# A change to a kernel

A Trainium2 kernel in raw Bass. Each change is traced through the code before it is run; then its result is given, and at the end why.

## The inputs

From the reference program:

~~~python
kernel_name = 'mk_gnn_ffn_d2_gnn_r8_4d6b20'
~~~

The reference program's inputs, by name, type and shape:

~~~text
x: float32 [1250, 512]
src: int32 [21250]
dst: int32 [21250]
L0_gnn_W: float32 [512, 512]
L0_gnn_b: float32 [512]
L0_gnn_gamma: float32 [512]
L0_gnn_beta: float32 [512]
L0_ffn_Wq: float32 [512, 1024]
L0_ffn_bq: float32 [1024]
L0_ffn_keys: float32 [8, 2, 256, 64]
L0_ffn_w_down: float32 [65536, 512]
L0_ffn_w_up: float32 [65536, 512]
L1_gnn_W: float32 [512, 512]
L1_gnn_b: float32 [512]
L1_ffn_W: float32 [8, 512, 512]
~~~

## The kernel

This version passes the check below. Parts that the changes do not touch are left out, as marked.

~~~python
from contextlib import ExitStack
import numpy as np
import concourse.bass as bass
from concourse import mybir
F32 = mybir.dt.float32
F16 = mybir.dt.float16
I32 = mybir.dt.int32
U32 = mybir.dt.uint32
ALU = mybir.AluOpType
ACT = mybir.ActivationFunctionType
AX = mybir.AxisListType
P = 128
N = 1250
D = 512
E = 21250
NT = -(-N // P)
NPAD = NT * P
LAST = N - (NT - 1) * P
FT = D // P
H = 8
NK = 256
HK = H * 8
EPS = 1e-5
BPS = 4
SPAN = BPS * P
NS = -(-E // SPAN)
TAIL = E - (NS - 1) * SPAN
NO_NODE = 4096
FAR = 1000.0
CHUNKS = [(0, 512), (512, 512), (1024, N - 1024)]
GS = 2
NG = HK // GS
RING = 8
DB = 4
BINS = 8
ROW = 2 * D + 1
ID0 = 2000.0
XR = 4
MOST = (NPAD + BINS * (P - 1)) // P
ROUNDS = -(-(MOST - XR // 2) // XR) + 1
FEWEST = -(-(NT - XR // 2) // XR) + 1
SLOTS = ROUNDS * XR
UNITS = [(f, c0, n) for f in range(FT) for c0, n in CHUNKS]
NU = len(UNITS)
Y_STATS, Y_NORM = -14, -11
HEADS = (-4, -3, -1, 0, 2, 3, 5, 6)
BEST, PLACE, CODES, MATCH, ROWS, INDEX, SOFTMAX = 8, 9, 10, 11, 12, 13, 15
Y_ROOT, Y_FLIP, Y_COPY = -13, -10, -9
QUERIES = (-9, -7, -5, -3)
Q_COPY = (-8, -6, -4, -2)
SCORES = (-6, -5, -3, -2, 0, 1, 3, 4)
EXPS = 12
LATE = 11
X_ADD, X_STATS, X_ROOT, X_NORM = 4, 5, 6, 7
UNIT_MM = [8 + 2 * u for u in range(NU)]
UNIT_ADD = [11 + 2 * u for u in range(NU)]
def at_search(i, g):
    return [(i + a, g - NG * (a - 1) - (LATE if i + a == 1 else 0)) for a in (1, 2) if i + a < NT]
class Net:
    pass
def lay_out(nc, ctx, k):
    def sb(name, cols, dt=F32, rows=P):
        return ctx.enter_context(nc.sbuf_tensor(name, [rows, cols], dt))
    k.AT = sb("AT", NT * NPAD)
    k.x = sb("x", NT * D)
    k.big = sb("big", 16 * 1024)
    k.qk = sb("qk", 4096 + 2048)
    k.outT = sb("outT", FT * NPAD)
    k.y = sb("y", 3 * D)
    k.yT = sb("yT", D)
    k.qT = sb("qT", H * P)
    k.gt = sb("gt", D)
    k.diag = sb("diag", DB * GS * P)
    k.b1 = k.qk[:, 0:D]
    k.h0 = k.big[:, 0:5120]
    k.ei = k.big[0:NS, 0:2 * SPAN].bitcast(I32)
    k.ef = k.big[0:NS, 2 * SPAN:4 * SPAN]
    k.aggT = k.big[:, 5120:10240]
    k.stage = k.big[:, 10240:12800]
    k.w0 = k.big[:, 12800:14848]
    k.dinvB = k.big[:, 14848:16128]
    k.zero = k.big[:, 2048:2304].bitcast(F16)
    k.tab = k.big[:, 3584:3584 + (BPS + 1) * NS]
    k.tabv = k.tab.rearrange("p (q c) -> p q c", c=BPS + 1)
    k.dstp = k.big[:, 4096:4096 + BPS * NS]
    k.now = k.big[:, 4096 + BPS * NS:4096 + BPS * NS + BPS + 1]
    k.dnow = k.big[:, 4096 + BPS * NS + 8:4096 + BPS * NS + 8 + BPS - 1]
    k.tile_iota = k.gt[:, 0:P // 2].bitcast(F16)
    k.iota = k.big[:, 4440:4440 + NPAD // 2].bitcast(F16)
    k.ones = k.big[:, 16128:16256]
    k.iotai = k.big[:, 5120:5120 + NPAD].bitcast(I32)
    oh = k.outT[:, 0:BPS * (NPAD + P) // 2].bitcast(F16)
    k.ohs = [oh[:, b * NPAD:(b + 1) * NPAD] for b in range(BPS)]
    k.ohd = [oh[:, BPS * NPAD + b * P:BPS * NPAD + (b + 1) * P] for b in range(BPS)]
    k.dg = k.outT[:, 0:NT * P]
    k.wq = k.qk[:, 0:4096]
    k.keys = k.qk[:, 4096:6144]
    k.h1 = k.gt
    k.agg1 = k.outT
    k.gtt = [k.gt, k.diag]
    k.w1 = [k.qT[:, 0:D], k.qT[:, D:2 * D], k.diag[:, 0:D], k.diag[:, D:2 * D]]
    k.zx = [k.AT[:, t * ROW:(t + 1) * ROW] for t in range(NT)]
    k.zxv = k.AT[:, 0:NT * ROW].rearrange("p (t c) -> p t c", c=ROW)
    k.upper = k.y[:, 0:P]
    k.ones1 = k.y[:, P:2 * P]
    k.xb = [k.x[:, r * NPAD:r * NPAD + ROW] for r in range(XR)]
    k.zT = [k.yT, k.gt]
    k.ident = sb("ident", P)
    k.eps = sb("eps", 1)
    k.thr = sb("thr", NT)
# ... lines 111 to 137 left out
    k.tst = sb("tst", 12)
    k.tmv = sb("tmv", 4)
    k.tsd = sb("tsd", 4)
    k.hco = sb("hco", 1)
    k.top = sb("top", 2 * HK)
    k.topi = sb("topi", 2 * HK, U32)
    k.topf = sb("topf", 2 * HK, F16)
    k.best = sb("best", HK)
    k.pos = sb("pos", HK, U32)
    k.posab = sb("posab", 2 * HK, U32)
    k.posf = sb("posf", 2 * HK, F16)
    k.iab = sb("iab", 2 * HK)
    k.pick = sb("pick", 2 * H * 64)
    k.all = k.pick[:, 0:H * 64]
    k.pickh = k.pick[:, 0:H * 64].bitcast(F16)
    k.idx = [sb(f"idx{b}", HK, I32) for b in range(2)]
    k.sm = sb("sm", HK)
    k.ex = k.sm
    k.ssum = sb("ssum", 2 * H)
    k.prob = sb("prob", 2 * HK)
    k.inner = sb("inner", HK)
    def piece(at, n):
        return k.pick[:, at:at + n]
    k.gtb = piece(0, NT * (BINS - 1))
    k.mem = piece(80, NT)
    k.sel = piece(96, NT * BINS)
    k.rank = piece(176, NT * BINS)
    k.cnt = piece(256, (NT + 1) * BINS)
    k.cmp = piece(344, BINS * NT)
    k.tiles = piece(424, BINS)
    k.base = piece(432, BINS)
    k.lt8 = piece(440, BINS * BINS)
    k.posn = piece(504, NT)
    k.binf = piece(520, SLOTS)
    k.cmps = piece(544, SLOTS * BINS)
    k.iotas = piece(704, SLOTS)
    k.iotasi = piece(724, SLOTS).bitcast(I32)
    k.bini = piece(744, SLOTS).bitcast(I32)
    k.posi = piece(764, NT).bitcast(I32)
    k.ids = piece(774, NT).bitcast(I32)
    k.oid = [piece(784 + r, 1).bitcast(I32) for r in range(XR)]
    k.used = piece(790, 1)
    k.less = piece(791, 1)
    k.begun = piece(792, ROUNDS)
    k.fullf = piece(802, 1)
    k.rounds = piece(804, 2).bitcast(I32)
    k.last_full = piece(806, 1).bitcast(I32)
    def ps(name, cols, dt=F32):
        return ctx.enter_context(nc.psum_tensor(name, [P, cols], dt))
    k.acc = [ps(f"acc{s}", 3 * 512) for s in range(2)]
    k.tr = [ps(f"tr{s}", 512) for s in range(2)]
    banks = [k.acc[s][:, b * 512:(b + 1) * 512] for s in range(2) for b in range(3)]
    k.TK = [k.tr[0][:, :], k.tr[1][:, :]]
    k.YT = banks[1]
    k.G = [banks[0], banks[1]]
    k.ZB = banks[0:2]
    k.RK = banks[4:6]
    k.Q = banks[1]
    k.S = [banks[2:4], banks[4:6]]
    k.O = [k.tr[0][:, :], k.tr[1][:, :]]
def program(nc, x_d, src_d, dst_d, w0t_d, par_d, wq_d, keys_d, wdu_d, w1_d, b1_d, we_d, out_d):
    k = Net()
    with ExitStack() as ctx:
        k.nc = nc
        lay_out(nc, ctx, k)
        def sem(name):
            return ctx.enter_context(nc.semaphore(name))
        k.s_seen = sem("s_seen")
        k.consts = sem("consts")
        k.stage_zero = sem("stage_zero")
        k.edges_pre = sem("edges_pre")
        k.xpad = sem("xpad")
        k.edges_in = sem("edges_in")
        k.x_in = sem("x_in")
        k.w_in = sem("w_in")
        k.par_in = sem("par_in")
        k.wq_in = sem("wq_in")
        k.keys_in = sem("keys_in")
        k.b1_in = sem("b1_in")
        k.finished = sem("finished")
        k.rounds_ready = sem("rounds_ready")
        k.xb_ready = sem("xb_ready")
        k.edge_f = sem("edge_f")
        k.ov_done = sem("ov_done")
        k.stats0 = sem("stats0")
        k.sd0_ready = sem("sd0_ready")
        k.edgeT_ready = sem("edgeT_ready")
        k.edgeT_done = sem("edgeT_done")
        k.lowT_ready = sem("lowT_ready")
        k.lh_ready = sem("lh_ready")
        k.row_ready = sem("row_ready")
        k.bounds_ready = sem("bounds_ready")
        k.oh_ready = sem("oh_ready")
        k.oh_used = sem("oh_used")
        k.ohd_ready = sem("ohd_ready")
        k.ohd_free = sem("ohd_free")
        k.acc_ready = sem("acc_ready")
        k.stage_ready = sem("stage_ready")
        k.trp_ready = sem("trp_ready")
        k.at_done = sem("at_done")
        k.degs_ready = sem("degs_ready")
        k.degsq_ready = sem("degsq_ready")
        k.dego_ready = sem("dego_ready")
        k.degosq_ready = sem("degosq_ready")
        k.h0_ready = sem("h0_ready")
        k.dg_ready = sem("dg_ready")
        k.dinvB_psum = sem("dinvB_psum")
        k.dinvB_ready = sem("dinvB_ready")
        k.agg_ready = sem("agg_ready")
        k.aggT_done = sem("aggT_done")
        k.out_ready = sem("out_ready")
        k.outT_done = sem("outT_done")
        k.bnvar_ready = sem("bnvar_ready")
        k.bnsd_ready = sem("bnsd_ready")
        k.bn_ready = sem("bn_ready")
        k.gelu_done = sem("gelu_done")
        k.ht_ready = sem("ht_ready")
        k.g_ready = sem("g_ready")
        k.g_used = sem("g_used")
        k.tk_ready = sem("tk_ready")
        k.x1_done = sem("x1_done")
        k.yvar_ready = sem("yvar_ready")
        k.ysd_ready = sem("ysd_ready")
        k.xvar_ready = sem("xvar_ready")
        k.xsd_ready = sem("xsd_ready")
        k.y_ready = sem("y_ready")
        k.yt_ready = sem("yt_ready")
        k.yT_done = sem("yT_done")
        k.q_ready = sem("q_ready")
        k.qT_done = sem("qT_done")
        k.s_ready = sem("s_ready")
        k.topk_done = sem("topk_done")
        k.idx_ready = sem("idx_ready")
        k.exp_in = sem("exp_in")
        k.exp_done = sem("exp_done")
        k.prob_ready = sem("prob_ready")
        k.inner_ready = sem("inner_ready")
        k.diag_ready = sem("diag_ready")
        k.grp_done = sem("grp_done")
        k.x2_done = sem("x2_done")
        k.g1_ready = sem("g1_ready")
        k.x3_done = sem("x3_done")
        k.var4_ready = sem("var4_ready")
        k.sd4_ready = sem("sd4_ready")
        k.z_ready = sem("z_ready")
        k.zt_ready = sem("zt_ready")
        k.zT_done = sem("zT_done")
        k.e_ready = sem("e_ready")
        k.w1_in = sem("w1_in")
        k.we_in = sem("we_in")
        k.cleared = sem("cleared")
        k.e_consts = sem("e_consts")
        k.ids_ready = sem("ids_ready")
        k.sel_ready = sem("sel_ready")
        k.rank_psum = sem("rank_psum")
        k.pos_ready = sem("pos_ready")
        k.sorted = sem("sorted")
        k.x4_done = sem("x4_done")
        k.x4_seen = sem("x4_seen")
        k.loaded = [sem(f"loaded{r}") for r in range(XR)]
        k.stored = [sem(f"stored{r}") for r in range(XR)]
        k.landed = [ctx.enter_context(nc.semaphore(f"landed{r}")) for r in range(RING)]
        k.x_d, k.src_d, k.dst_d, k.w0t_d, k.par_d, k.wq_d = x_d, src_d, dst_d, w0t_d, par_d, wq_d
        k.zs_d = nc.dram_tensor("sorted_rows", (SLOTS * P, ROW), F32).ap()
        k.keys_d, k.wdu_d, k.w1_d, k.b1_d, k.we_d, k.out_d = keys_d, wdu_d, w1_d, b1_d, we_d, out_d
        block = ctx.enter_context(nc.Block())
        @block.sync
        def _(sp):
            sync_program(sp, k)
        @block.gpsimd
        def _(pool):
            pool_program(pool, k)
        @block.scalar
        def _(act):
            act_program(act, k)
        @block.vector
        def _(dve):
            dve_program(dve, k)
        @block.tensor
        def _(pe):
            pe_program(pe, k)
def sync_program(sp, k):
# ... lines 320 to 340 left out
    sp.dma_start(k.keys, k.keys_d).then_inc(k.keys_in, 16)
    sp.wait_ge(k.grp_done, NT * NG + RING)
    sp.wait_ge(k.x2_done, NT)
    sp.dma_start(k.b1, k.b1_d.partition_broadcast(P)).then_inc(k.b1_in, 16)
# ... lines 345 to 356 left out
    def load(q, tiles):
        for r in range(tiles):
            sp.wait_ge(k.stored[r], q * 16)
            sp.dma_start(k.xb[r], k.zs_d[bass.ds(q * (XR * P) + r * P, P), :]).then_inc(k.loaded[r], 16)
# ... lines 361 to 367 left out
def pool_program(pool, k):
# ... lines 369 to 414 left out
    for i in range(NT):
        pool.wait_ge(k.idx_ready, i + 1)
        for g in range(NG):
            r = g % RING
            pool.wait_ge(k.grp_done, i * NG + g + 1)
            for s in range(GS):
                j = g * GS + s
# ... lines 422 to 449 left out
    def store(m, r):
        pool.wait_ge(k.x4_done, m + 3)
        pool.sem_inc(k.x4_seen, 1)
        pool.indirect_dma_start(out=k.out_d, out_offset=bass.IndirectOffsetOnAxis(ap=k.oid[r], axis=0),
                                in_=k.xb[r][:, D:2 * D], in_offset=None, bounds_check=N - 1,
                                oob_is_err=False).then_inc(k.stored[r], 16)
# ... lines 456 to 464 left out
def act_program(act, k):
    copy = ACT.Copy
    act.wait_ge(k.consts, 1)
    act.wait_ge(k.edgeT_ready, 1)
    by_step = "p (c q) -> p q c"
    act.activation(k.dstp.rearrange("p (q c) -> p q c", c=BPS),
                   k.tr[0][:, 0:BPS * NS].rearrange(by_step, c=BPS), copy)
    act.activation(k.tabv[:, :, BPS:BPS + 1],
                   k.tr[0][:, (BPS - 1) * NS:BPS * NS].unsqueeze(2), copy)
    act.activation(k.tabv[:, :, 0:BPS],
                   k.tr[1][:, 0:BPS * NS].rearrange(by_step, c=BPS), copy).then_inc(k.edgeT_done, 1)
    act.wait_ge(k.row_ready, 1)
    act.activation(k.row[:, :], k.tr[0][0:1, 0:3 * NT], copy).then_inc(k.lh_ready, 1)
    def count_rows(t, s):
        act.wait_ge(k.acc_ready, t + 1)
        act.wait_ge(k.trp_ready, t * 3 - 3)
        act.activation(k.stage[:, s * NPAD:s * NPAD + N], k.acc[s][:, 0:N], copy,
                       accum_out=k.degin[:, bass.ds(t, 1)]).then_inc(k.stage_ready, 1)
    def count_cols(t, s):
        at = k.AT[:, :].rearrange("p (j c) -> p j c", c=NPAD)
        for b, j0 in enumerate((0, 4, 8)):
            n = min(4, NT - j0)
            act.wait_ge(k.trp_ready, t * 3 + b + 1)
            act.activation(at[:, j0:j0 + n, bass.ds(t * P, P)],
                           k.tr[(s + b) % 2][:, 0:n * P].rearrange("p (j c) -> p j c", c=P),
                           copy).then_inc(k.at_done, 1)
    act.wait_ge(k.acc_ready, 1)
    act.wait_ge(k.cleared, 16 * -(-SLOTS * ROW // (2 * NPAD)))
    act.activation(k.stage[:, 0:N], k.acc[0][:, 0:N], copy, accum_out=k.degin[:, 0:1]).then_inc(k.stage_ready, 1)
    act.wait_ge(k.acc_ready, 2)
    act.activation(k.stage[:, NPAD:NPAD + N], k.acc[1][:, 0:N], copy,
                   accum_out=k.degin[:, 1:2]).then_inc(k.stage_ready, 1)
    count_cols(0, 0)
    with act.Fori(1, NT // 2) as h:
        count_rows(2 * h, 0)
        count_cols(2 * h - 1, 1)
        count_rows(2 * h + 1, 1)
        count_cols(2 * h, 0)
    count_cols(NT - 1, 1)
    act.wait_ge(k.stats0, 1)
    act.activation(k.rs[:, 0:NT], k.mv[:, NT:2 * NT], ACT.Sqrt, bias=k.eps[:, :]).then_inc(k.sd0_ready, 1)
    act.wait_ge(k.degs_ready, 1)
    act.activation(k.dsq[:, 0:2 * NT], k.deg[:, 0:2 * NT], ACT.Sqrt).then_inc(k.degsq_ready, 1)
    act.wait_ge(k.dinvB_psum, 1)
    act.activation(k.dinvB[:, 0:512], k.tr[0][:, :], copy)
    act.activation(k.dinvB[:, 512:1024], k.tr[1][:, :], copy).then_inc(k.dinvB_ready, 1)
    act.wait_ge(k.dinvB_psum, 2)
    act.activation(k.dinvB[:, 1024:NPAD], k.tr[0][:, 0:NPAD - 1024], copy).then_inc(k.dinvB_ready, 1)
    act.wait_ge(k.dego_ready, 1)
    act.activation(k.dsq[:, 2 * NT:3 * NT], k.deg[:, 2 * NT:3 * NT], ACT.Sqrt).then_inc(k.degosq_ready, 1)
    act.wait_ge(k.par_in, 16)
    for o in range(FT):
        act.wait_ge(k.out_ready, o + 1)
        act.activation(k.outT[:, o * NPAD:o * NPAD + N], k.acc[o % 2][:, 0:N], ACT.Identity,
                       bias=k.par[:, o:o + 1]).then_inc(k.outT_done, 1)
    act.wait_ge(k.bnvar_ready, 1)
    act.activation(k.bsd[:, :], k.bmv[:, FT:2 * FT], ACT.Sqrt, bias=k.eps[:, :]).then_inc(k.bnsd_ready, 1)
    act.wait_ge(k.bn_ready, 1)
    def gelu(i, par):
        if i > 1:
            act.wait_ge(k.tk_ready, i - 1)
        for o in range(FT):
            ins = act.activation(k.gtt[par][:, o * P:(o + 1) * P], k.outT[:, o * NPAD + i * P:o * NPAD + (i + 1) * P],
                                 ACT.Gelu, bias=k.bsc[:, FT + o:FT + o + 1], scale=k.bsc[:, o:o + 1])
        ins.then_inc(k.gelu_done, 1)
    def y_root(i):
        act.wait_ge(k.yvar_ready, i + 1)
        act.activation(k.tsd[:, 0:1], k.tmv[:, 2:3], ACT.Sqrt, bias=k.eps[:, :]).then_inc(k.ysd_ready, 1)
    def x_root(i):
        act.wait_ge(k.xvar_ready, i + 1)
        act.activation(k.tsd[:, 1:2], k.tmv[:, 3:4], ACT.Sqrt, bias=k.eps[:, :]).then_inc(k.xsd_ready, 1)
    def copy_yT(i):
        act.wait_ge(k.yt_ready, i + 1)
        act.activation(k.yT[:, :], k.YT, copy).then_inc(k.yT_done, 1)
    def copy_q(i, c):
        act.wait_ge(k.q_ready, 4 * i + c + 1)
        if c == 0:
            act.wait_ge(k.s_ready, i * H)
        for h in (2 * c, 2 * c + 1):
            act.activation(k.qT[:, h * P:(h + 1) * P], k.Q[:, (h % 4) * P:(h % 4 + 1) * P], ACT.Identity,
                           bias=k.par[:, 4 * FT + h:4 * FT + h + 1]).then_inc(k.qT_done, 1)
    def exps(i):
        act.wait_ge(k.exp_in, i + 1)
        act.activation(k.ex[:, :], k.sm[:, :], ACT.Exp).then_inc(k.exp_done, 1)
    def search_step(i, at):
        if at == Y_ROOT:
            y_root(i)
        if at == Y_COPY:
            copy_yT(i)
        if at in Q_COPY:
            copy_q(i, Q_COPY.index(at))
        if at == EXPS:
            exps(i)
    def tile(i):
        for g in range(NG):
            if i and g == X_ROOT:
                x_root(i - 1)
            for j, at in at_search(i, g):
                search_step(j, at)
            n = i * NG + g
            act.wait_ge(k.inner_ready, n + 1)
            act.wait_ge(k.grp_done, n + 1 - DB + RING)
            for s in range(GS):
                j = g * GS + s
                c = (n % DB) * GS + s
                ins = act.activation(k.diag[:, c * P:(c + 1) * P], k.ident[:, :], ACT.Relu,
                                     scale=k.inner[:, j:j + 1])
            ins.then_inc(k.diag_ready, 1)
    gelu(0, 0)
    for at in range(Y_ROOT, EXPS + 1):
        search_step(0, at)
    for i in range(1, NT):
        gelu(i, i % 2)
    for at in range(Y_ROOT, -LATE):
        search_step(1, at)
    for i in range(NT):
        tile(i)
    x_root(NT - 1)
    with act.Fori(0, NT) as t:
        act.wait_ge(k.var4_ready, t + 1)
        act.activation(k.rs[:, bass.ds(t, 1)], k.mv[:, bass.ds(t + NT, 1)], ACT.Sqrt,
                       bias=k.eps[:, :]).then_inc(k.sd4_ready, 1)
    def copy_zT(m, par):
        act.wait_ge(k.zt_ready, m + 1)
        act.activation(k.zT[par][:, :], k.ZB[par], copy).then_inc(k.zT_done, 1)
    act.wait_ge(k.rounds_ready, 1)
    rounds = act.value_load(k.rounds[0:1, 0:1], min_val=FEWEST, max_val=ROUNDS)
    full = act.value_load(k.rounds[0:1, 1:2], min_val=FEWEST - 1, max_val=ROUNDS - 1)
    with act.Fori(0, full) as q:
        for r in range(XR):
            copy_zT(q * XR + r, r % 2)
# ... lines 596 to 598 left out
def dve_program(dve, k):
    def stats(tile, t):
        dve.bn_stats(k.st[:, 6 * t:6 * t + 6], tile)
# ... lines 602 to 604 left out
    dve.tensor_reduce(k.mm[:, 0:1], k.ef[:, 0:SPAN], AX.X, ALU.min)
    dve.tensor_reduce(k.mm[:, 1:2], k.ef[:, 0:SPAN], AX.X, ALU.max)
    dve.wait_ge(k.consts, 1)
    dve.tensor_copy(k.iota, k.iotai)
# ... lines 609 to 621 left out
    dve.tensor_reduce(lo, k.acc[0][0:NT, 0:NS], AX.X, ALU.min)
    dve.tensor_reduce(hi, k.acc[0][0:NT, NS:2 * NS], AX.X, ALU.max)
    dve.drain()
    dve.tensor_scalar(pos, hi, 0.0, None, ALU.is_gt)
    dve.tensor_scalar(hi, hi, 1.0, None, ALU.max)
    dve.drain()
    dve.tensor_tensor(lo, lo, pos, ALU.mult)
# ... lines 629 to 661 left out
    dve.tensor_scalar(k.deg[:, 0:NT], k.degin[:, :], 1.0, None, ALU.add)
    dve.tensor_scalar(k.deg[:, NT:2 * NT], k.degin[:, :], 1.0, None, ALU.max)
    dve.drain().then_inc(k.degs_ready, 1)
    dve.wait_ge(k.sd0_ready, 1)
# ... lines 666 to 684 left out
    dve.drain()
    dve.tensor_scalar(k.deg[:, 2 * NT:3 * NT], k.degin[:, :], -1.0, 1.0, ALU.add, ALU.max)
    dve.drain().then_inc(k.dego_ready, 1)
    for t in range(NT):
        tile = k.x[:, t * D:(t + 1) * D]
        dve.tensor_scalar(tile, tile, k.pq[:, t:t + 1], k.pq[:, NT + t:NT + t + 1], ALU.mult, ALU.subtract)
    dve.wait_ge(k.degosq_ready, 1)
    dve.reciprocal(k.dri[:, 2 * NT:3 * NT], k.dsq[:, 2 * NT:3 * NT])
    dve.wait_ge(k.dinvB_ready, 2)
    for f in range(FT):
        dve.wait_ge(k.agg_ready, f + 1)
        dve.tensor_tensor(k.aggT[:, f * NPAD:f * NPAD + N], k.acc[f % 2][:, 0:N], k.dinvB[:, 0:N],
                          ALU.mult).then_inc(k.aggT_done, 1)
    dve.memset(k.outT[:, :].rearrange("p (o c) -> p o c", c=NPAD)[:, :, N:NPAD], 0.0)
    bmv = k.bmv[:, :].rearrange("p (c o) -> p o c", c=2)
    for o in range(FT):
        dve.wait_ge(k.outT_done, o + 1)
        for c, (c0, n) in enumerate(CHUNKS):
            dve.bn_stats(k.bst[:, (o * 3 + c) * 6:(o * 3 + c + 1) * 6], k.outT[:, o * NPAD + c0:o * NPAD + c0 + n])
        dve.drain()
        dve.bn_aggr(bmv[:, o, :], k.bst[:, o * 18:(o + 1) * 18])
    dve.drain().then_inc(k.bnvar_ready, 1)
    dve.wait_ge(k.bnsd_ready, 1)
    dve.reciprocal(k.bsd[:, :], k.bsd[:, :])
    dve.wait_ge(k.par_in, 16)
    dve.drain()
    dve.tensor_tensor(k.bsc[:, 0:FT], k.bsd[:, :], k.par[:, FT:2 * FT], ALU.mult)
    dve.drain()
    dve.tensor_tensor(k.bsc[:, FT:2 * FT], k.bsc[:, 0:FT], k.bmv[:, 0:FT], ALU.mult)
    dve.drain()
    dve.tensor_tensor(k.bsc[:, FT:2 * FT], k.par[:, 2 * FT:3 * FT], k.bsc[:, FT:2 * FT], ALU.subtract)
    dve.drain().then_inc(k.bn_ready, 1)
    def add_gelu(i, par):
        dve.wait_ge(k.tk_ready, i + 1)
        tile = k.x[:, i * D:(i + 1) * D]
        dve.tensor_tensor(tile, tile, k.TK[par], ALU.add).then_inc(k.x1_done, 1)
    add_gelu(0, 0)
    dve.memset(k.tmv[:, :], 1.0)
    dve.drain()
    def y_stats(i):
        dve.bn_stats(k.tst[:, 0:6], k.x[:, i * D:(i + 1) * D])
        dve.drain()
        dve.bn_aggr(k.tmv[:, 0:4:2], k.tst[:, 0:6]).then_inc(k.yvar_ready, 1)
    def y_norm(i):
        dve.wait_ge(k.ysd_ready, i + 1)
        dve.reciprocal(k.tsd[:, 2:3], k.tsd[:, 0:1])
        dve.drain()
        dve.tensor_scalar(k.y[:, (i % 3) * D:(i % 3 + 1) * D], k.x[:, i * D:(i + 1) * D], k.tmv[:, 0:1],
                          k.tsd[:, 2:3], ALU.subtract, ALU.mult).then_inc(k.y_ready, 1)
    def x_add(i):
        dve.wait_ge(k.grp_done, i * NG + NG + RING)
        tile = k.x[:, i * D:(i + 1) * D]
        dve.tensor_tensor(tile, tile, k.O[i % 2], ALU.add).then_inc(k.x2_done, 1)
    def x_stats(i):
        dve.drain()
        dve.bn_stats(k.tst[:, 6:12], k.x[:, i * D:(i + 1) * D])
        dve.drain()
        dve.bn_aggr(k.tmv[:, 1:4:2], k.tst[:, 6:12]).then_inc(k.xvar_ready, 1)
    def x_norm(i):
        dve.wait_ge(k.xsd_ready, i + 1)
        dve.reciprocal(k.tsd[:, 3:4], k.tsd[:, 1:2])
        dve.drain()
        dve.tensor_tensor(k.hco[:, :], k.tsd[:, 3:4], k.dri[:, i + 2 * NT:i + 2 * NT + 1], ALU.mult)
        dve.drain()
        dve.tensor_scalar(k.h1[:, :], k.x[:, i * D:(i + 1) * D], k.tmv[:, 1:2], k.hco[:, :],
                          ALU.subtract, ALU.mult).then_inc(k.ht_ready, 1)
    def add_unit(j, u, bank):
        f, c0, n = UNITS[u]
        piece = k.agg1[:, f * NPAD + c0:f * NPAD + c0 + n]
        dve.wait_ge(k.g_ready, j * NU + u + 1)
        dve.tensor_tensor(piece, piece, k.G[bank][:, 0:n], ALU.add).then_inc(k.g_used, 1)
    def top_head(i, h):
        dve.wait_ge(k.s_ready, i * H + h + 1)
        dve.sem_inc(k.s_seen, 1)
        for c in range(2):
            dve.max(k.top[:, c * HK + h * 8:c * HK + h * 8 + 8], k.S[h % 2][c][:, 0:NK])
        dve.drain()
        for c in range(2):
            dve.max_index(k.topi[:, c * HK + h * 8:c * HK + h * 8 + 8],
                          k.top[:, c * HK + h * 8:c * HK + h * 8 + 8], k.S[h % 2][c][:, 0:NK])
        dve.drain().then_inc(k.topk_done, 1)
    def best():
        shape = [P, H, 8, 8]
        t1 = k.top[:, 0:HK].rearrange("p (h a) -> p h a", h=H).unsqueeze(3).to_broadcast(shape)
        t2 = k.top[:, HK:2 * HK].rearrange("p (h b) -> p h b", h=H).unsqueeze(2).to_broadcast(shape)
        dve.tensor_tensor(k.all.rearrange("p (h a b) -> p h a b", h=H, a=8), t1, t2, ALU.add)
        dve.tensor_copy(k.topf[:, :], k.topi[:, :])
        dve.drain()
        for h in range(H):
            dve.max(k.best[:, h * 8:h * 8 + 8], k.all[:, h * 64:(h + 1) * 64])
    def place():
        dve.drain()
        for h in range(H):
            dve.max_index(k.pos[:, h * 8:h * 8 + 8], k.best[:, h * 8:h * 8 + 8], k.all[:, h * 64:(h + 1) * 64])
    def codes():
        dve.drain()
        best = k.best[:, :].rearrange("p (h a) -> p h a", a=8)
        dve.tensor_tensor(k.sm[:, :].rearrange("p (h a) -> p h a", a=8), best,
                          best[:, :, 0:1].to_broadcast([P, H, 8]), ALU.subtract).then_inc(k.exp_in, 1)
        dve.tensor_scalar(k.posab[:, 0:HK], k.pos[:, :], 3, None, ALU.logical_shift_right)
        dve.tensor_scalar(k.posab[:, HK:2 * HK], k.pos[:, :], 7, None, ALU.bitwise_and)
        dve.drain()
        dve.tensor_copy(k.posf[:, :], k.posab[:, :])
    def match():
        dve.drain()
        dve.tensor_tensor(k.pickh.rearrange("p (j a) -> p j a", a=8),
                          k.posf[:, :].unsqueeze(2).to_broadcast([P, 2 * HK, 8]),
                          k.iota8h[:, :].unsqueeze(1).to_broadcast([P, 2 * HK, 8]), ALU.is_equal)
    def rows():
        dve.drain()
        pick4 = k.pickh.rearrange("p (h j a) -> p h j a", h=2 * H, a=8)
        dve.tensor_tensor(pick4, pick4, k.topf[:, :].rearrange("p (h a) -> p h a", a=8).unsqueeze(2)
                          .to_broadcast([P, 2 * H, 8, 8]), ALU.mult)
    def index(i):
        dve.drain()
        dve.tensor_reduce(k.iab[:, :], k.pickh.rearrange("p (j a) -> p j a", a=8), AX.X, ALU.add)
        dve.drain()
        dve.scalar_tensor_tensor(k.idx[i % 2][:, :], k.iab[:, 0:HK], float(NK), k.iab[:, HK:2 * HK],
                                 ALU.mult, ALU.add).then_inc(k.idx_ready, 1)
    def softmax(i):
        dve.wait_ge(k.exp_done, i + 1)
        ex = k.ex[:, :].rearrange("p (h a) -> p h a", a=8)
        dve.tensor_reduce(k.ssum[:, 0:H], ex, AX.X, ALU.add)
        dve.drain()
        dve.reciprocal(k.ssum[:, H:2 * H], k.ssum[:, 0:H])
        dve.drain()
        dve.tensor_tensor(k.prob[:, (i % 2) * HK:(i % 2 + 1) * HK].rearrange("p (h a) -> p h a", a=8), ex,
                          k.ssum[:, H:2 * H].unsqueeze(2).to_broadcast([P, H, 8]), ALU.mult)
        dve.drain()
    def search_step(i, at):
        if at == Y_STATS:
            y_stats(i)
        if at == Y_NORM:
            y_norm(i)
        if at in HEADS:
            top_head(i, HEADS.index(at))
        if at == BEST:
            best()
        if at == PLACE:
            place()
        if at == CODES:
            codes()
        if at == MATCH:
            match()
        if at == ROWS:
            rows()
        if at == INDEX:
            index(i)
        if at == SOFTMAX:
            softmax(i)
    def tile(i):
        for g in range(NG):
            if i and g == X_ADD:
                x_add(i - 1)
            if i and g == X_STATS:
                x_stats(i - 1)
            if i and g == X_NORM:
                x_norm(i - 1)
            if i and g in UNIT_ADD:
                add_unit(i - 1, UNIT_ADD.index(g), 0)
            if i > 1 and g + NG in UNIT_ADD:
                add_unit(i - 2, UNIT_ADD.index(g + NG), 0)
            for j, at in at_search(i, g):
                search_step(j, at)
            if i == 0 and g < NT:
                loops = k.AT[:, g * NPAD + g * P:g * NPAD + (g + 1) * P]
                dve.tensor_tensor(loops, loops, k.ident[:, :], ALU.subtract)
            if i == 0 and g >= NG - FT:
                dve.memset(k.agg1[:, (g - NG + FT) * NPAD:(g - NG + FT + 1) * NPAD], 0.0)
            n = i * NG + g
            r = g % RING
            dve.wait_ge(k.landed[r], (n // RING + 1) * (16 * GS))
            for s in range(GS):
                j = g * GS + s
                slot = (r * GS + s) * 2 * D
                ins = dve.tensor_tensor_reduce(
                    out=k.big[:, slot:slot + D], in0=k.big[:, slot:slot + D],
                    in1=k.y[:, (i % 3) * D:(i % 3 + 1) * D],
                    scale=k.prob[:, (i % 2) * HK + j:(i % 2) * HK + j + 1], scalar=0.0, op0=ALU.mult, op1=ALU.add,
                    accum_out=k.inner[:, j:j + 1])
            ins.then_inc(k.inner_ready, 1)
    for at in range(Y_STATS, SOFTMAX + 1):
        search_step(0, at)
    for i in range(1, NT):
        add_gelu(i, i % 2)
    dve.drain()
    for at in range(Y_STATS, -LATE):
        search_step(1, at)
    for i in range(NT):
        tile(i)
    for u in range(NU):
        if UNIT_ADD[u] >= NG:
            add_unit(NT - 2, u, 0)
    x_add(NT - 1)
    x_stats(NT - 1)
    x_norm(NT - 1)
    for u in range(NU):
        add_unit(NT - 1, u, u % 2)
    dve.drain()
    def normed_row(t):
        dve.wait_ge(k.sd4_ready, t + 1)
        dve.reciprocal(k.rs[:, NT + t:NT + t + 1], k.rs[:, t:t + 1])
        dve.drain()
        dve.tensor_scalar(k.zx[t][:, 0:D], k.zx[t][:, D:2 * D], k.mv[:, t:t + 1], k.rs[:, NT + t:NT + t + 1],
                          ALU.subtract, ALU.mult)
    for t in range(NT):
        dve.wait_ge(k.g1_ready, t + 1)
        dve.wait_ge(k.xb_ready, t + 1)
        dve.scalar_tensor_tensor(k.zx[t][:, D:2 * D], k.tr[t % 2][:, :], k.dri[:, NT + t:NT + t + 1],
                                 k.x[:, t * D:(t + 1) * D], ALU.mult, ALU.add).then_inc(k.x3_done, 1)
        dve.drain()
        stats(k.zx[t][:, D:2 * D], t)
        if t:
            normed_row(t - 1)
        else:
            dve.wait_ge(k.e_consts, 1)
            dve.tensor_tensor(k.lt8.rearrange("p (a b) -> p a b", a=BINS),
                              k.iota8[:, :].unsqueeze(1).to_broadcast([P, BINS, BINS]),
                              k.iota8[:, :].unsqueeze(2).to_broadcast([P, BINS, BINS]), ALU.is_lt)
# ... lines 904 to 963 left out
    def finish(m, r):
        dve.wait_ge(k.e_ready, m + 1)
        dve.tensor_scalar(k.oid[r], k.xb[r][:, 2 * D:ROW], -1.0, ID0, ALU.mult, ALU.add)
        dve.tensor_tensor(k.xb[r][:, D:2 * D], k.xb[r][:, D:2 * D], k.tr[r % 2][:, :], ALU.add)
        dve.drain().then_inc(k.x4_done, 1)
# ... lines 969 to 977 left out
def pe_program(pe, k):
# ... lines 979 to 988 left out
        ins = pe.transpose(k.acc[0][0:NT, c * NS:(c + 1) * NS], k.ov[:, (2 + c) * NT:(3 + c) * NT],
                           k.ident[0:NS, 0:NS])
# ... lines 991 to 1015 left out
    def flip(t, s, b):
        if b == 0:
            pe.wait_ge(k.stage_ready, t + 1)
        pe.wait_ge(k.at_done, t * 3 + b - 1 if not isinstance(t, int) else max(t * 3 + b - 1, 0))
        for j in range(4 * b, min(4 * b + 4, NT)):
            ins = pe.transpose(k.tr[(s + b) % 2][:, (j - 4 * b) * P:(j - 4 * b + 1) * P],
                               k.stage[:, s * NPAD + j * P:s * NPAD + (j + 1) * P], ident)
        ins.then_inc(k.trp_ready, 1)
# ... lines 1024 to 1039 left out
    def aggregate(h, f, s, ready, at=None):
        for t in range(NT):
            if f == 0:
                pe.wait_ge(ready, t + 1)
            for c0, n in CHUNKS:
                ins = pe.matmul(k.acc[s][:, c0:c0 + n], h[:, t * D + f * P:t * D + (f + 1) * P],
                                k.AT[:, t * NPAD + c0:t * NPAD + c0 + n], start=(t == 0), stop=(t == NT - 1))
        return ins
    aggregate(k.h0, 0, 0, k.h0_ready).then_inc(k.agg_ready, 1)
    pe.wait_ge(k.dg_ready, 1)
    for t in range(8):
        ins = pe.matmul(k.tr[t // 4][:, (t % 4) * P:(t % 4 + 1) * P], k.ones, k.dg[:, t * P:(t + 1) * P],
                        start=True, stop=True)
    ins.then_inc(k.dinvB_psum, 1)
    pe.wait_ge(k.dinvB_ready, 1)
    for t in range(8, NT):
        ins = pe.matmul(k.tr[0][:, (t - 8) * P:(t - 7) * P], k.ones, k.dg[:, t * P:(t + 1) * P],
                        start=True, stop=True)
    ins.then_inc(k.dinvB_psum, 1)
    for f in range(1, FT):
        if f >= 2:
            pe.wait_ge(k.aggT_done, f - 1)
        aggregate(k.h0, f, f % 2, k.h0_ready).then_inc(k.agg_ready, 1)
    pe.wait_ge(k.w_in, 16)
    for o in range(FT):
        pe.wait_ge(k.aggT_done, FT - 1 if o == 0 else FT)
        if o >= 2:
            pe.wait_ge(k.outT_done, o - 1)
        for f in range(FT):
            if f == FT - 1:
                pe.wait_ge(k.aggT_done, FT)
            for c0, n in CHUNKS:
                ins = pe.matmul(k.acc[o % 2][:, c0:c0 + n], k.w0[:, f * D + o * P:f * D + (o + 1) * P],
                                k.aggT[:, f * NPAD + c0:f * NPAD + c0 + n], start=(f == 0), stop=(f == FT - 1))
        ins.then_inc(k.out_ready, 1)
    def flip_gelu(i, par):
        pe.wait_ge(k.gelu_done, i + 1)
        if i > 1:
            pe.wait_ge(k.x1_done, i - 1)
        for o in range(FT):
            ins = pe.transpose(k.TK[par][:, o * P:(o + 1) * P], k.gtt[par][:, o * P:(o + 1) * P], ident)
        ins.then_inc(k.tk_ready, 1)
    flip_gelu(0, 0)
    def flip_y(i):
        pe.wait_ge(k.y_ready, i + 1)
        for f in range(FT):
            c = (i % 3) * D + f * P
            ins = pe.transpose(k.YT[:, f * P:(f + 1) * P], k.y[:, c:c + P], ident)
        ins.then_inc(k.yt_ready, 1)
    def queries(i, c):
        pe.wait_ge(k.yT_done, i + 1)
        pe.wait_ge(k.qT_done, i * H + 2 * c)
        for h in (2 * c, 2 * c + 1):
            for f in range(FT):
                ins = pe.matmul(k.Q[:, (h % 4) * P:(h % 4 + 1) * P],
                                k.wq[:, f * H * P + h * P:f * H * P + (h + 1) * P],
                                k.yT[:, f * P:(f + 1) * P], start=(f == 0), stop=(f == FT - 1))
        ins.then_inc(k.q_ready, 1)
    def scores(i, h):
        pe.wait_ge(k.qT_done, i * H + h + 1)
        pe.wait_ge(k.topk_done, max(i * H + h - 1, 0))
        for c in range(2):
            half = slice(64 * c, 64 * c + 64)
            ins = pe.matmul(k.S[h % 2][c][:, 0:NK], k.qT[half, h * P:(h + 1) * P],
                            k.keys[half, h * NK:(h + 1) * NK], start=True, stop=True)
        ins.then_inc(k.s_ready, 1)
    def unit(j, u, bank, ahead):
        f, c0, n = UNITS[u]
        pe.wait_ge(k.ht_ready, j + 1)
        pe.wait_ge(k.g_used, max(j * NU + u - ahead, 0))
        pe.matmul(k.G[bank][:, 0:n], k.h1[:, f * P:(f + 1) * P], k.AT[:, j * NPAD + c0:j * NPAD + c0 + n],
                  start=True, stop=True).then_inc(k.g_ready, 1)
    def search_step(i, at):
        if at == Y_FLIP:
            flip_y(i)
        if at in QUERIES:
            queries(i, QUERIES.index(at))
        if at in SCORES:
            scores(i, SCORES.index(at))
    def tile(i):
        for g in range(NG):
            for j, at in at_search(i, g):
                search_step(j, at)
            if i and g in UNIT_MM:
                unit(i - 1, UNIT_MM.index(g), 0, 0)
            n = i * NG + g
            pe.wait_ge(k.diag_ready, n + 1)
            for s in range(GS):
                slot = ((g % RING) * GS + s) * 2 * D + D
                c = ((n % DB) * GS + s) * P
                ins = pe.matmul(k.O[i % 2], k.diag[:, c:c + P], k.big[:, slot:slot + D],
                                start=(g == 0 and s == 0), stop=(g == NG - 1 and s == GS - 1))
            ins.then_inc(k.grp_done, 1)
    pe.wait_ge(k.wq_in, 16)
    pe.wait_ge(k.keys_in, 16)
    pe.sem_inc(k.grp_done, RING)
    for at in range(Y_FLIP, SCORES[-1] + 1):
        search_step(0, at)
    for i in range(1, NT):
        flip_gelu(i, i % 2)
    pe.wait_ge(k.x1_done, NT)
    for i in range(NT):
        tile(i)
    for u in range(NU):
        unit(NT - 1, u, u % 2, 0 if u == 0 else 1)
    pe.wait_ge(k.g_used, NT * NU)
    pe.wait_ge(k.x2_done, NT)
    pe.wait_ge(k.w1_in, 16 * FT)
    for t in range(NT):
        if t >= 2:
            pe.wait_ge(k.x3_done, t - 1)
        for f in range(FT):
            ins = pe.matmul(k.tr[t % 2][:, :], k.agg1[:, f * NPAD + t * P:f * NPAD + (t + 1) * P],
                            k.w1[f], start=(f == 0), stop=(f == FT - 1))
        ins.then_inc(k.g1_ready, 1)
    pe.wait_ge(k.sel_ready, 1)
    pe.wait_ge(k.e_consts, 1)
    pe.matmul(k.RK[0][:, 0:NT * BINS], k.upper, k.sel, start=True, stop=True)
    pe.matmul(k.RK[1][:, 0:NT * BINS], k.ones1, k.sel, start=True, stop=True).then_inc(k.rank_psum, 1)
    pe.wait_ge(k.pos_ready, 1)
    pe.wait_ge(k.we_in, 16 * BINS)
    def flip_z(m, r, use):
        pe.wait_ge(k.loaded[r], use * 16 + 16)
        for f in range(FT):
            ins = pe.transpose(k.ZB[r % 2][:, f * P:(f + 1) * P], k.xb[r][:, f * P:(f + 1) * P], ident)
        ins.then_inc(k.zt_ready, 1)
    def expert(m, r):
        pe.wait_ge(k.zT_done, m + 1)
        pe.wait_ge(k.x4_done, m + 1)
        b = pe.value_load(k.bini[0:1, bass.ds(m, 1)], min_val=0, max_val=BINS - 1)
        for f in range(FT):
            ins = pe.matmul(k.tr[r % 2][:, :], k.zT[r % 2][:, f * P:(f + 1) * P],
                            k.big[:, bass.ds(b * (FT * D) + f * D, D)], start=(f == 0), stop=(f == FT - 1))
        ins.then_inc(k.e_ready, 1)
    pe.wait_ge(k.rounds_ready, 1)
    rounds = pe.value_load(k.rounds[0:1, 0:1], min_val=FEWEST, max_val=ROUNDS)
    full = pe.value_load(k.rounds[0:1, 1:2], min_val=FEWEST - 1, max_val=ROUNDS - 1)
    last = pe.value_load(k.last_full[0:1, 0:1], min_val=FEWEST - 2, max_val=ROUNDS - 2)
    flip_z(0, 0, 0)
    with pe.Fori(0, last) as q:
        for r in range(XR):
            flip_z(q * XR + r + 1, (r + 1) % XR, q + (r + 1) // XR)
            expert(q * XR + r, r)
# ... lines 1183 to 1192 left out
def kernel(**inputs):
# ... lines 1194 to 1196 left out
    def cols(v):
        return v.reshape(-1, P).T
    arrays = {
# ... lines 1200 to 1203 left out
        "in_wq": a["L0_ffn_Wq"],
        "in_keys": a["L0_ffn_keys"].transpose(1, 3, 0, 2).reshape(P, H * NK),
        "in_wdu": np.concatenate([a["L0_ffn_w_down"], a["L0_ffn_w_up"]], axis=1),
        "in_w1": a["L1_gnn_W"], "in_b1": a["L1_gnn_b"], "in_we": a["L1_ffn_W"],
# ... lines 1208 to 1210 left out
    args = [nc.dram_tensor(n, v.shape, mybir.dt.from_np(v.dtype), kind="ExternalInput").ap()
            for n, v in arrays.items()]
    args.append(nc.dram_tensor("out", (N, D), F32, kind="ExternalOutput").ap())
# ... lines 1214 to 1217 left out
~~~

## The check

Each version is built for the chip and then run in the instruction-level simulator with its race detector on. The run must end, and the outputs must be finite and agree with the reference within bounds. A version can fail by a data race, a semaphore race, a deadlock, NaN or inf, wrong values, a read of memory that it has not written, or a refusal by the build. The simulator fills memory that was never written with NaN and refuses most reads of bytes that still belong to an earlier tile.

## Change 1, to the kernel above

~~~diff
--- before.py
+++ after.py
@@ -42,13 +42,13 @@
 SLOTS = ROUNDS * XR
 UNITS = [(f, c0, n) for f in range(FT) for c0, n in CHUNKS]
 NU = len(UNITS)
-Y_STATS, Y_NORM = -14, -11
-HEADS = (-4, -3, -1, 0, 2, 3, 5, 6)
+Y_STATS, Y_NORM = -17, -14
+HEADS = (-7, -5, -3, -1, 1, 3, 5, 7)
 BEST, PLACE, CODES, MATCH, ROWS, INDEX, SOFTMAX = 8, 9, 10, 11, 12, 13, 15
-Y_ROOT, Y_FLIP, Y_COPY = -13, -10, -9
-QUERIES = (-9, -7, -5, -3)
-Q_COPY = (-8, -6, -4, -2)
-SCORES = (-6, -5, -3, -2, 0, 1, 3, 4)
+Y_ROOT, Y_FLIP, Y_COPY, Y_KEEP = -16, -13, -12, -2
+QUERIES = (-12, -10, -8, -6)
+Q_COPY = (-11, -9, -7, -5)
+SCORES = (-9, -7, -5, -3, -1, 1, 3, 5)
 EXPS = 12
 LATE = 11
 X_ADD, X_STATS, X_ROOT, X_NORM = 4, 5, 6, 7
@@ -66,7 +66,7 @@
     k.big = sb("big", 16 * 1024)
     k.qk = sb("qk", 4096 + 2048)
     k.outT = sb("outT", FT * NPAD)
-    k.y = sb("y", 3 * D)
+    k.y = sb("y", 2 * D)
     k.yT = sb("yT", D)
     k.qT = sb("qT", H * P)
     k.gt = sb("gt", D)
@@ -193,7 +193,8 @@
     k.ZB = banks[0:2]
     k.RK = banks[4:6]
     k.Q = banks[1]
-    k.S = [banks[2:4], banks[4:6]]
+    k.S = banks[2:4]
+    k.Y = banks[4:6]
     k.O = [k.tr[0][:, :], k.tr[1][:, :]]
 def program(nc, x_d, src_d, dst_d, w0t_d, par_d, wq_d, keys_d, wdu_d, w1_d, b1_d, we_d, out_d):
     k = Net()
@@ -261,6 +262,7 @@
         k.xvar_ready = sem("xvar_ready")
         k.xsd_ready = sem("xsd_ready")
         k.y_ready = sem("y_ready")
+        k.y_kept = sem("y_kept")
         k.yt_ready = sem("yt_ready")
         k.yT_done = sem("yT_done")
         k.q_ready = sem("q_ready")
@@ -536,6 +538,11 @@
     def copy_yT(i):
         act.wait_ge(k.yt_ready, i + 1)
         act.activation(k.yT[:, :], k.YT, copy).then_inc(k.yT_done, 1)
+    def keep_y(i):
+        act.wait_ge(k.y_ready, i + 1)
+        if i >= 2:
+            act.wait_ge(k.inner_ready, (i - 1) * NG)
+        act.activation(k.Y[i % 2], k.y[:, (i % 2) * D:(i % 2 + 1) * D], copy).then_inc(k.y_kept, 1)
     def copy_q(i, c):
         act.wait_ge(k.q_ready, 4 * i + c + 1)
         if c == 0:
@@ -551,6 +558,8 @@
             y_root(i)
         if at == Y_COPY:
             copy_yT(i)
+        if at == Y_KEEP:
+            keep_y(i)
         if at in Q_COPY:
             copy_q(i, Q_COPY.index(at))
         if at == EXPS:
@@ -729,7 +738,7 @@
         dve.wait_ge(k.ysd_ready, i + 1)
         dve.reciprocal(k.tsd[:, 2:3], k.tsd[:, 0:1])
         dve.drain()
-        dve.tensor_scalar(k.y[:, (i % 3) * D:(i % 3 + 1) * D], k.x[:, i * D:(i + 1) * D], k.tmv[:, 0:1],
+        dve.tensor_scalar(k.y[:, (i % 2) * D:(i % 2 + 1) * D], k.x[:, i * D:(i + 1) * D], k.tmv[:, 0:1],
                           k.tsd[:, 2:3], ALU.subtract, ALU.mult).then_inc(k.y_ready, 1)
     def x_add(i):
         dve.wait_ge(k.grp_done, i * NG + NG + RING)
@@ -757,11 +766,11 @@
         dve.wait_ge(k.s_ready, i * H + h + 1)
         dve.sem_inc(k.s_seen, 1)
         for c in range(2):
-            dve.max(k.top[:, c * HK + h * 8:c * HK + h * 8 + 8], k.S[h % 2][c][:, 0:NK])
+            dve.max(k.top[:, c * HK + h * 8:c * HK + h * 8 + 8], k.S[c][:, 0:NK])
         dve.drain()
         for c in range(2):
             dve.max_index(k.topi[:, c * HK + h * 8:c * HK + h * 8 + 8],
-                          k.top[:, c * HK + h * 8:c * HK + h * 8 + 8], k.S[h % 2][c][:, 0:NK])
+                          k.top[:, c * HK + h * 8:c * HK + h * 8 + 8], k.S[c][:, 0:NK])
         dve.drain().then_inc(k.topk_done, 1)
     def best():
         shape = [P, H, 8, 8]
@@ -853,13 +862,15 @@
                 dve.memset(k.agg1[:, (g - NG + FT) * NPAD:(g - NG + FT + 1) * NPAD], 0.0)
             n = i * NG + g
             r = g % RING
+            if g == 0:
+                dve.wait_ge(k.y_kept, i + 1)
             dve.wait_ge(k.landed[r], (n // RING + 1) * (16 * GS))
             for s in range(GS):
                 j = g * GS + s
                 slot = (r * GS + s) * 2 * D
                 ins = dve.tensor_tensor_reduce(
                     out=k.big[:, slot:slot + D], in0=k.big[:, slot:slot + D],
-                    in1=k.y[:, (i % 3) * D:(i % 3 + 1) * D],
+                    in1=k.Y[i % 2],
                     scale=k.prob[:, (i % 2) * HK + j:(i % 2) * HK + j + 1], scalar=0.0, op0=ALU.mult, op1=ALU.add,
                     accum_out=k.inner[:, j:j + 1])
             ins.then_inc(k.inner_ready, 1)
@@ -1083,7 +1094,7 @@
     def flip_y(i):
         pe.wait_ge(k.y_ready, i + 1)
         for f in range(FT):
-            c = (i % 3) * D + f * P
+            c = (i % 2) * D + f * P
             ins = pe.transpose(k.YT[:, f * P:(f + 1) * P], k.y[:, c:c + P], ident)
         ins.then_inc(k.yt_ready, 1)
     def queries(i, c):
@@ -1097,10 +1108,10 @@
         ins.then_inc(k.q_ready, 1)
     def scores(i, h):
         pe.wait_ge(k.qT_done, i * H + h + 1)
-        pe.wait_ge(k.topk_done, max(i * H + h - 1, 0))
+        pe.wait_ge(k.topk_done, i * H + h)
         for c in range(2):
             half = slice(64 * c, 64 * c + 64)
-            ins = pe.matmul(k.S[h % 2][c][:, 0:NK], k.qT[half, h * P:(h + 1) * P],
+            ins = pe.matmul(k.S[c][:, 0:NK], k.qT[half, h * P:(h + 1) * P],
                             k.keys[half, h * NK:(h + 1) * NK], start=True, stop=True)
         ins.then_inc(k.s_ready, 1)
     def unit(j, u, bank, ahead):
@@ -1138,6 +1149,8 @@
     for i in range(1, NT):
         flip_gelu(i, i % 2)
     pe.wait_ge(k.x1_done, NT)
+    for at in range(Y_FLIP, -LATE):
+        search_step(1, at)
     for i in range(NT):
         tile(i)
     for u in range(NU):
~~~

### Trace

1. Hunks in order.
 - The slot tables shift. `Y_STATS, Y_NORM = -17, -14`, flip -13, queries -12..-6, scores -9..5 and heads -7..7. `Y_KEEP = -2` is new.
 - `k.y` shrinks from 3*D to 2*D columns.
 - `k.S` becomes banks 2 and 3, one pair. `k.Y` takes banks 4 and 5.
 - Semaphore `y_kept` is new.
 - ACT gets `keep_y`, a copy of y into `k.Y[i % 2]`, with its dispatch.
 - `y_norm` and `flip_y` use i % 2.
 - `top_head` and `scores` use `k.S[c]`. `scores` waits `topk_done >= i*H + h`.
 - DVE waits `y_kept >= i + 1` at g == 0, and `tensor_tensor_reduce` reads `k.Y[i % 2]`.
 - PE gets a prologue `range(Y_FLIP, -LATE)` for tile 1.

2. Slot mapping. NG = 64/2 = 32 and NT = 10. In tile i, tile i+1 runs slot g and tile i+2 runs slot g-32; tile 1 runs slot g-11 inside tile 0. Slots below -11 of tile 1 must therefore run in the prologues. DVE covers -17..-12 (stats, norm), ACT covers -16..-12 (root, copy_yT), and PE now covers -13, -12 (flip, queries c=0). At g=0 ACT does copy_q(1,0) and at g=1 PE does queries(1,1). No slot of tile 1 is skipped or repeated.

3. Prologue cycle? PE flip_y(1) waits `y_ready >= 2` from DVE slot -14, which waits `ysd_ready` from ACT -16. PE queries(1,0) waits `yT_done >= 2` from ACT -12 and `qT_done >= 8` from tile 0. All of it comes after the gelu phase on each engine, so nothing points backward. flip_y(1) overwrites bank 1, last read by copy_q(0,3). scores(0,7) waited `qT_done >= 8` earlier on PE, so that is ordered.

4. Single S pair: can PE overwrite a bank that DVE reads? For head h PE waits `topk_done >= i*H+h`, so head h-1 is fully consumed; the increment sits on `dve.drain()` after `max_index`. Head 0 of tile 1 waits for 8, head 7 of tile 9 for 79. The two halves c land in different banks, so the row tiles do not share a bank.

5. Does that tighter wait deadlock? Head h-1 is taken at DVE slot HEADS[h-1] = -7,-5,-3,-1,1,3,5. PE needs it at SCORES[h] = -7,-5,-3,-1,1,3,5, the same slot. DVE's head at slot s needs scores issued at s-2, which come before PE's slot s. DVE group n needs `landed`, and pool's `grp_done >= n+1` with the initial RING of 8 means PE group n-8. PE waiting at slot s for DVE slot s therefore closes. In the tile 0 prologue the order of steps is the same, with no group waits.

6. Q and qT. queries(c+1) waits `qT_done` for pair c, copied by ACT one slot after the query. scores(h=4) at -1 needs copy c=2 at -7; h=6 at 3 needs c=3 at -5. copy_q(i,0) waits `s_ready >= i*H`. Tile 2 in tile 0: flip at g=19, queries at g=20, copy at g=21; tile 1's last scores is at slot 5, g=16. Tile 2 head 0 is at g=25 against tile 1 `best` at g=19 and `index` at g=24, so `k.top` and `k.topi` are free by then. The counts stay monotone.

7. `keep_y(i)` bank hazard. For i ≥ 2 it runs in ACT tile i-2 at g=30, while DVE still reads `k.Y[i % 2]` for tile i-2. The line `act.wait_ge(k.inner_ready, (i - 1) * NG)` needs every group of tile i-2: i=2 waits 32, i=9 waits 256. The last reads are therefore complete before the write. DVE's next tile reads the other bank, so no bank is shared.

8. Can that wait hang? ACT stops before its diag for g=30 and needs DVE through g=31.
 - DVE g=31 needs rows landed, hence PE group 23, which is done because diag 29 has been issued.
 - DVE g=31 also does add_unit(u=10), matmul at PE slot 28, which waits for add u=9 at DVE g=29. That add needs matmul u=9 at PE 26.
 - Head 3 at slot -1 (g=31) needs scores at PE g=29, whose topk wait is for head 2 at DVE g=29.
 - PE reaches g=29 with diag 28, issued.
 
 Nothing in DVE g=30 or 31 needs ACT past g=29. PE's unit at g=30 waits add u=10 at DVE g=31, which needs only slot 28. It closes.

9. Tile 1's keep is slot -2, g=9 of tile 0, with no inner wait; bank 5 has no reader then. Tile 0's keep is in the prologue. `y_kept` reaches 1, 2, 3.. in tile order from ACT alone, and DVE's waits at g=0 of tiles 0, 1, 2 ask for 1, 2, 3. Each keep is issued earlier, so every first read is of written bytes.

10. Two y slots: y_norm(i) in tile i-2 at g=18 overwrites y(i-2). ACT's read of y(i-2) ended before DVE passed `y_kept >= i-1` at g=0 of that tile. flip_y(i-2) precedes the scores whose `s_ready` DVE already waited for. y_norm(2) runs in tile 0 at g=18 after `y_kept >= 1`; y_norm(9) runs in tile 7 after `y_kept >= 8`. Both close.

11. Other users of banks 4 and 5. ACT's `outT` copies read acc[1] before its own keep_y(0), which also follows `y_ready`, itself behind DVE's `outT_done` waits. `RK` is written by PE after `g_used >= NT*NU`, behind DVE's last group. The writes of `upper` and `ones1` in `k.y` are in left-out lines. Tile 9 formerly read y slot 0 through its last group; now columns 0:2P are last read for tile 8, so a fence for the old reads is late enough.

12. Operand legality. The reduce has one SBUF tensor and one PSUM tensor, both F32, [P,512]; the Trainium skill's PSUM page allows a VectorE instruction at most one PSUM tensor input, which is met. ACT writes a 4-byte dtype into one 2 KiB bank. SBUF shrinks, PSUM stays at 8 banks, and one more semaphore is taken, out of the 256 on the core, of which some are reserved.

13. Statistics scratch: y_stats at g=15, root 16, norm 18 use tmv columns 0, 2 and tsd 0, 2. The x chain at 5, 6, 7 uses columns 1, 3. y_stats(i) follows the earlier `ysd_ready` wait, so ACT's read is over. top_head(7) at 7 ends in a drain before `best` at 8.

14. Weighing: no fault is found in the printed lines. The riskiest access is ACT's write of `k.Y[i % 2]` two tiles ahead, closed by `act.wait_ge(k.inner_ready, (i - 1) * NG)`. The residual risk is a left-out line that uses the old third y slot. The forecast is a pass.

Verdict before the run: it passes the check (chance of passing: 88 in 100).

### Result

The version passed the check. It also gave the right result on a Trainium2 chip.

## Why change 1 passed

A near version deadlocked:

~~~text
DeadlockException: Deadlock detected!
simulate(): machine quiescent with 14 timeline(s) still parked — deadlock:
  Core 0: PE waits for ACT, ACT waits for PE.
  The program has branches, so an instruction said to be still to come may never run.
  Core 0: PE is stuck at I-8250 (Matmult, kernel.py:1141): diag_ready (Sem171) is 0 and must be >= 1. ACT I-2937 (Activation, kernel.py:579) would add 1, but comes 6 instructions after I-2929, where ACT is stuck; 319 more instructions would add to it.
[cut]
~~~

From that version to this one:

~~~diff
--- before.py
+++ after.py
@@ -1150,4 +1150,6 @@
         flip_gelu(i, i % 2)
     pe.wait_ge(k.x1_done, NT)
+    for at in range(Y_FLIP, -LATE):
+        search_step(1, at)
     for i in range(NT):
         tile(i)
~~~

For tile 1, `at_search` gives tile 0 the slots g - 11, so its in-tile work starts at -11. The change moves `Y_FLIP` to -13 and the first query to -12, both below that. On PE only the added loop `for at in range(Y_FLIP, -LATE): search_step(1, at)` issues them: `flip_y(1)` and `queries(1, 0)`. Before the change, flip stood at -10 and the first query at -9, so tile 0 itself covered them and PE needed no such loop.

The near version lacks exactly those two lines. ACT's own prologue, `range(Y_ROOT, -LATE)`, still reaches slot -12 and runs `copy_yT(1)`, which waits `yt_ready >= 2`. Without `flip_y(1)` the next flip on PE is `flip_y(2)` at g = 19 of tile 0, behind PE's first wait on `diag_ready`, so the second increment cannot come.

The message shows ACT stuck at I-2929, before any diag: `diag_ready` is 0, and I-2937 would add the first of 320 increments (319 more follow it), which is NT * NG. I-2929 is likely that `copy_yT(1)`; the message does not name its semaphore. PE is stuck at the first `diag_ready >= 1` in `tile(0)`.

The deciding rule comes from the code: every slot of tile 1 below -LATE must be issued by a prologue on each engine that has work there. With the loop, flip and first query run once each, after `x1_done`, and ACT proceeds.

The trace in hindsight. The forecast was right. Step 2 decided it: it listed the slots of tile 1 below -11 for DVE, ACT and PE and found each covered. Step 3 then showed that the PE prologue waits only on earlier work.

Recounted and right: slot -2 of tile 2 at g=30, the waits 32 and 256, the last `topk_done` wait of 79, and `UNIT_MM` and `UNIT_ADD` for u=10 at 28 and 31.

Step 11 rested partly on left-out lines for the writes of `upper` and `ones1`. The passing run settles for the checker that no unseen line breaks on the missing third y slot. The chip run gave the right result as well.

To carry over. When a change moves slots of a software pipeline earlier, compare each engine's earliest slot with the first slot its steady loop reaches, and check that a prologue on that same engine issues every slot below it exactly once.
